# A change to a kernel

A Trainium2 kernel in raw Bass. Each change is traced through the code before it is run; then its result is given, and at the end why.

## The inputs

From the reference program:

~~~python
kernel_name = 'mk_seq_preln_d1_jaxref_r8_e2c8a8'
~~~

The reference program's inputs, by name, type and shape:

~~~text
L0_attn_x: float32 [8, 256, 128]
L0_attn_Wqkv: float32 [3072, 128]
L0_attn_bqkv: float32 [3072]
L0_attn_Wout: float32 [128, 1024]
L0_attn_bout: float32 [128]
L0_attn_rel_k_emb: float32 [129, 64]
L0_attn_rel_v_emb: float32 [129, 64]
L0_attn_alphas_raw: float32 [3, 16]
L0_ffn_base_w: float32 [128, 128]
L0_ffn_base_b: float32 [128]
L0_ffn_lora_A: float32 [128, 8]
L0_ffn_lora_B: float32 [8, 8, 128]
L0_ffn_router_w: float32 [8, 128]
L0_ffn_router_b: float32 [8]
~~~

## The kernel

This version passes the check below. Parts that the changes do not touch are left out, as marked.

~~~python
import numpy as np
import concourse.bass as bass
from concourse import mybir
from contextlib import ExitStack
def preln_attention_ffn(nc: bass.Bass, x_d, wqkv_d, bqkv_d, wout_d, bout_d, relk_d, relv_d, relvc_d, alphas_d,
                        wffn_d, bffn_d, lorab_d, out_d):
    f32, bf16 = mybir.dt.float32, mybir.dt.bfloat16
    ALU, ACT = mybir.AluOpType, mybir.ActivationFunctionType
    AX = mybir.AxisListType
    B, N, DIM = x_d.shape
    P = 128
    VOCAB, DH = relv_d.shape
    MAXREL = (VOCAB - 1) // 2
    NP = wqkv_d.shape[1] // (3 * P)
    ORDER = alphas_d.shape[1] // NP
    TOPK = 32
    ROUNDS = TOPK // 8
    SCALE = DH ** -0.5
    E_ = 8
    R_ = lorab_d.shape[0] // E_
    SCALING = 16 / R_
    EPS = 1e-5
    T = N // P
    TILES = B * T
    PAIRS = B * NP
    HEADS = 2 * PAIRS
    LOW = -3.0e38
    PENALTY = 1.0e30
    STEEP = 2.0 ** 64
    WIN = 192
    FILL = MAXREL - 1
    DYN = P + FILL
    ROW = 2 * DYN + P
    LEFT = MAXREL
    AROW = 2 * WIN + 2 * MAXREL
    FFN = DIM + E_ + R_
    DRING = 4
    band_d = [nc.dram_tensor(f"band_scratch{i}", (P, 2 * ROW), f32).ap() for i in range(2)]
    diag_d = [nc.dram_tensor(f"diag_scratch{i}", (P, AROW), f32).ap() for i in range(DRING)]
    ctx = ExitStack()
    with ctx:
        def sb(name, shape, dt=f32):
            return ctx.enter_context(nc.sbuf_tensor(name, shape, dt))
        def sem(name):
            return ctx.enter_context(nc.semaphore(name))
# ... lines 46 to 77 left out
        skew = [sb(f"skew{i}", [P, 2, T, WIN]) for i in range(2)]
        s_sb = [sb(f"s_sb{i}", [P, T, N]) for i in range(4)]
        top8 = [sb(f"top8_{i}", [P, T, TOPK]) for i in range(2)]
        work = [sb(f"work{t}", [P, 2, N]) for t in range(T)]
        pen = [sb(f"pen{i}", [P, T, N]) for i in range(2)]
        nmax = [sb(f"nmax{i}", [P, T]) for i in range(2)]
        limit = [sb(f"limit{i}", [P, T]) for i in range(2)]
        rsum = [sb(f"rsum{i}", [P, T]) for i in range(2)]
        rinv = [sb(f"rinv{i}", [P, T]) for i in range(2)]
        a_sb = [sb(f"a_sb{i}", [P, T, N]) for i in range(3)]
        aT = [sb(f"aT{i}", [P, 2, T, N]) for i in range(4)]
        clip = [sb(f"clip{i}", [P, 2, T, MAXREL]) for i in range(2)]
        diag = [sb(f"diag{i}", [P, 2, T, P]) for i in range(2)]
        diagT = [sb(f"diagT{i}", [P, 2, T, P]) for i in range(2)]
        r1T = [sb(f"r1T{i}", [P, N]) for i in range(3)]
# ... lines 93 to 105 left out
        def pb(name):
            return ctx.enter_context(nc.psum_tensor(name, [P, 512], f32))
# ... lines 108 to 116 left out
        relk_in, cols_in, w_in, w_in2, late_in, wout_in, ffn_in = (
            sem(n) for n in ("relk_in", "cols_in", "w_in", "w_in2", "late_in", "wout_in", "ffn_in"))
        made, scratch_zero = sem("made"), sem("scratch_zero")
        relk_done, cols_done, relv_done = sem("relk_done"), sem("cols_done"), sem("relv_done")
        alpha_exp, alpha_done, wk_done = sem("alpha_exp"), sem("alpha_done"), sem("wk_done")
# ... lines 122 to 124 left out
        p_ready, band_saved, band_filled = sem("p_ready"), sem("band_saved"), sem("band_filled")
        band_out = [sem(f"band_out{i}") for i in range(4)]
        skew_in = [sem(f"skew_in{i}") for i in range(4)]
        s_ready, s_saved, s_added = sem("s_ready"), sem("s_saved"), sem("s_added")
        top_step, nmax_done = sem("top_step"), sem("nmax_done")
        limit_done, ramp_done, pen_added = sem("limit_done"), sem("ramp_done"), sem("pen_added")
        exp_done, rinv_done, normed = sem("exp_done"), sem("rinv_done"), sem("normed")
        diag_out = [sem(f"diag_out{i}") for i in range(DRING)]
        diag_in = [sem(f"diag_in{i}") for i in range(DRING)]
        t_ready, t_saved = sem("t_ready"), sem("t_saved")
        g_ready, g_saved, clipped = sem("g_ready"), sem("g_saved"), sem("clipped")
        v_ready, v_saved = sem("v_ready"), sem("v_saved")
        r1_ready, r2_ready, r3_ready = sem("r1_ready"), sem("r2_ready"), sem("r3_ready")
# ... lines 138 to 148 left out
        def on(p):
            return 0 <= p < PAIRS
        def past(p):
            return min(p + 1, PAIRS)
        def reach(eng, semaphore, value):
            if value > 0:
                eng.wait_ge(semaphore, value)
        def ring(eng, semaphores, i):
            if i >= 0:
                eng.wait_ge(semaphores[i % len(semaphores)], 16 * (i // len(semaphores) + 1))
        SLOTS = range(-3, PAIRS + 4)
        MADE = 1 + 1 + 1 + 4 + 1 + 1 + 1
        DONE = TILES - T
        GROUPS = TILES // 4
        @block.sync
        def _(sp):
            for g in range(GROUPS):
                sp.dma_start(x_sb[:, 4 * g:4 * g + 4, :], x_d[2 * g:2 * g + 2].rearrange("b (t p) d -> p (b t) d", p=P)
                             ).then_inc(x_in[g], 16)
                if g == 0:
                    sp.dma_start(wqkv[:, 0:2, :], wqkv_d[:, 0:2 * 3 * P].rearrange("p (h c) -> p h c", h=2)).then_inc(w_in, 16)
            sp.dma_start(wqkv[:, 2:NP, :], wqkv_d[:, 2 * 3 * P:].rearrange("p (h c) -> p h c", h=NP - 2)).then_inc(w_in2, 16)
            sp.wait_ge(made, MADE)
            for i in range(2):
                dst = bass.AP(band_d[i].tensor, DYN, [[2 * ROW, P], [ROW, 2], [1, P]])
                sp.dma_start(dst, zeros[:, 0:2 * P].rearrange("p (h c) -> p h c", h=2)).then_inc(scratch_zero, 16)
            for dst, src in ((relvc[0:DH, :], relvc_d), (relvc[DH:P, :], relvc_d),
                             (relv[:, 0, :], relv_d[0:P, :]), (relv[:, 1, :], relv_d[1:VOCAB, :]),
# ... lines 177 to 179 left out
                             (al[DH:P], alphas_d[1:2, :].rearrange("o (h c) -> o h c", h=NP).to_broadcast([DH, NP, ORDER]))):
                sp.dma_start(dst, src).then_inc(late_in, 16)
            sp.wait_ge(scratch_zero, 16 * 2)
            def load_wout():
                for dst, src in ((wout[:], wout_d.rearrange("(h p) n -> p h n", p=P)), (bout[:], bout_d.to_broadcast([P, DIM]))):
                    sp.dma_start(dst, src).then_inc(wout_in, 16)
                for i in range(DRING):
                    dst = bass.AP(diag_d[i].tensor, 0, [[AROW, P], [LEFT + 2 * WIN, 2], [1, LEFT]])
                    sp.dma_start(dst, zeros[:, 0:2 * LEFT].rearrange("p (h c) -> p h c", h=2)).then_inc(scratch_zero, 16)
            def load_ffn():
                for dst, src in ((wffn[:], wffn_d), (bffn[:, 0:DIM + E_], bffn_d.to_broadcast([P, DIM + E_])),
                                 (lorab[0:E_ * R_, :], lorab_d), (lorab[E_ * R_:P, :], lorab_d)):
                    sp.dma_start(dst, src).then_inc(ffn_in, 16)
            def send_a(g):
                sp.wait_ge(normed, T * (g + 1))
                if g < DRING:
                    sp.wait_ge(scratch_zero, 16 * (2 + DRING))
                ring(sp, diag_in, g - DRING)
                src = bass.AP(a_sb[g % 3][:].tensor, 0, [[T * N, P], [N + MAXREL, T], [1, WIN]])
                dst = bass.AP(diag_d[g % DRING].tensor, LEFT, [[AROW, P], [WIN, T], [1, WIN]])
                sp.dma_start(dst, src).then_inc(diag_out[g % DRING], 16)
            def fetch_diagonals(g):
                p = g // 2
                ring(sp, diag_out, g)
                reach(sp, g_ready, p - 1)
                src = bass.AP(diag_d[g % DRING].tensor, 0, [[AROW + 1, P], [LEFT + WIN + 1, T], [1, P]])
                sp.dma_start(diag[p % 2][:, g % 2, :, :], src).then_inc(diag_in[g % DRING], 16)
            def slot(q):
                if on(q + 1):
                    p = q + 1
                    reach(sp, s_added, 2 * (p - 1))
                    for h in range(2):
                        ring(sp, band_out, 2 * p + h)
                        src = bass.AP(band_d[p % 2].tensor, h * ROW + P - 1, [[2 * ROW - 1, P], [DYN, T], [1, WIN]])
                        sp.dma_start(skew[p % 2][:, h, :, :], src).then_inc(skew_in[(2 * p + h) % 4], 16)
                if on(q - 1):
                    send_a(2 * q - 2)
                    fetch_diagonals(2 * q - 2)
                if on(q + 2):
                    p = q + 2
                    for h in range(2):
                        sp.wait_ge(band_filled, p + 1)
                        ring(sp, skew_in, 2 * p + h - 4)
                        dst = bass.AP(band_d[p % 2].tensor, h * ROW, [[2 * ROW, P], [DYN + P, T], [1, DYN]])
                        sp.dma_start(dst, band[p % 2][:, h, :].rearrange("p (t c) -> p t c", t=T)
                                     ).then_inc(band_out[(2 * p + h) % 4], 16)
                if on(q - 1):
                    send_a(2 * q - 1)
                    fetch_diagonals(2 * q - 1)
            for q in SLOTS:
                slot(q)
                if q == -1:
                    load_wout()
                if q == 2:
                    load_ffn()
            for i, (a, e) in enumerate(((0, 4), (4, B - 1), (B - 1, B))):
                sp.wait_ge(o_done, T * (i + 1))
                sp.dma_start(out_d[a:e].rearrange("b (t p) d -> p (b t) d", p=P), o_sb[:, T * a:T * e, :]).then_inc(out_sent, 16)
            sp.wait_ge(out_sent, 48)
        @block.gpsimd
        def _(pool):
            nc.gpsimd.memset(ones[:], 1.0).then_inc(made, 1)
            nc.gpsimd.memset(zeros[:], 0.0).then_inc(made, 1)
            pool.wait_ge(made, 2)
            nc.gpsimd.affine_select(out=ident[:], in_=ones[:], compare_op=ALU.is_equal, fill=0.0, base=0,
                                    pattern=[[-1, P]], channel_multiplier=1).then_inc(made, 1)
            for h in range(2):
                nc.gpsimd.affine_select(out=mask[:, h, 0, :], in_=ones[:, 0:MAXREL], compare_op=ALU.is_ge, fill=0.0,
                                        base=-1, pattern=[[1, MAXREL]], channel_multiplier=-1).then_inc(made, 1)
                nc.gpsimd.affine_select(out=mask[:, h, 1, :], in_=ones[:, 0:MAXREL], compare_op=ALU.is_ge, fill=0.0,
                                        base=-1 - MAXREL, pattern=[[-1, MAXREL]], channel_multiplier=1).then_inc(made, 1)
            pool.wait_ge(made, 7)
            nc.gpsimd.tensor_scalar(mask[:, :, 1, :], mask[:, :, 1, :], -1.0, 1.0, ALU.mult, ALU.mult).then_inc(made, 1)
            nc.gpsimd.memset(bffn[:, DIM + E_:FFN], 0.0).then_inc(made, 1)
            nc.gpsimd.memset(warm[:], 1.0).then_inc(made, 1)
            def add_skew(g):
                p = g // 2
                ring(pool, skew_in, g)
                pool.wait_ge(s_saved, g + 1)
                near = bass.AP(s_sb[g % 4][:].tensor, 0, [[T * N, P], [N + MAXREL, T], [1, WIN]])
                nc.gpsimd.tensor_tensor(near, near, skew[p % 2][:, g % 2, :, :], ALU.add).then_inc(s_added, 1)
            def negative_max(g):
                pool.wait_ge(top_step, 14 * g + 2)
                reach(pool, exp_done, T * (g - 1))
                nc.gpsimd.tensor_scalar(nmax[g % 2][:], top8[g % 2][:, :, 0], -1.0, 1.0, ALU.mult,
                                        ALU.mult).then_inc(nmax_done, 1)
            def scale_limit(g):
                pool.wait_ge(top_step, 14 * (g + 1))
                reach(pool, ramp_done, T * (g - 1))
                nc.gpsimd.tensor_scalar(limit[g % 2][:], top8[g % 2][:, :, TOPK - 1], STEEP, 1.0, ALU.mult,
                                        ALU.mult).then_inc(limit_done, 1)
            def fill_band(p):
                pool.wait_ge(band_saved, 2 * (p + 1))
                edges = bass.AP(band[p % 2][:].tensor, FILL, [[2 * T * DYN, P], [T * DYN, 2], [2 * P - 1, 2], [0, FILL]])
                beyond = bass.AP(band[p % 2][:].tensor, 0, [[2 * T * DYN, P], [T * DYN, 2], [FILL + 2 * P, 2], [1, FILL]])
                nc.gpsimd.tensor_scalar(beyond, edges, 1.0, 1.0, ALU.mult, ALU.mult).then_inc(band_filled, 1)
            def add_penalty(g):
                pool.wait_ge(ramp_done, T * (g + 1))
                nc.gpsimd.tensor_tensor(s_sb[g % 4][:], s_sb[g % 4][:], pen[g % 2][:], ALU.subtract).then_inc(pen_added, 1)
            def normalise(g):
                pool.wait_ge(rinv_done, g + 1)
                for t in range(T):
                    nc.gpsimd.tensor_scalar(a_sb[g % 3][:, t, :], a_sb[g % 3][:, t, :], rinv[g % 2][:, t:t + 1], 1.0,
                                            ALU.mult, ALU.mult).then_inc(normed, 1)
            def clip_block(p):
                pool.wait_ge(t_saved, 2 * p + 2)
                reach(pool, r1_ready, 2 * (p - 1))
                src = bass.AP(aT[p % 4][:].tensor, MAXREL, [[2 * T * N, P], [T * N, 2], [N + MAXREL, T], [1, MAXREL]])
                nc.gpsimd.tensor_tensor(clip[p % 2][:], src, mask[:], ALU.mult).then_inc(clipped, 1)
            def scale_wout(hp, a, e):
                pool.wait_ge(alpha_done, 1)
                pool.wait_ge(wout_in, 16 * 2)
                for i in range(a, e):
                    nc.gpsimd.tensor_scalar(wk[:, i, hp, :], wout[:, hp, :], al[:, hp, i:i + 1], 1.0, ALU.mult,
                                            ALU.mult).then_inc(wk_done, 1)
            def slot(q):
                if on(q - 1):
                    scale_limit(2 * q - 1)
                if on(q - 2):
                    clip_block(q - 2)
                if on(q):
                    negative_max(2 * q)
                if on(q - 1):
                    add_penalty(2 * q - 1)
                if on(q + 2):
                    fill_band(q + 2)
                if on(q):
                    add_skew(2 * q + 1)
                if on(q - 1):
                    normalise(2 * q - 1)
                if on(q):
                    scale_limit(2 * q)
                    negative_max(2 * q + 1)
                if 1 <= q <= NP:
                    scale_wout(q - 1, 0, 2)
                if on(q):
                    add_penalty(2 * q)
                if on(q + 1):
                    add_skew(2 * q + 2)
                if 1 <= q <= NP:
                    scale_wout(q - 1, 2, ORDER)
                if on(q):
                    normalise(2 * q)
            def add_base(i, a, e):
                pool.wait_ge(f_saved, e // T)
                if i == 2:
                    pool.wait_ge(z_done, 1)
                pool.wait_ge(y_done, e // T)
                nc.gpsimd.tensor_tensor(y_sb[:, a:e, :], y_sb[:, a:e, :], ffn[:, a:e, 0:DIM], ALU.add).then_inc(by_done, 1)
            for q in range(-3, PAIRS - 1):
                slot(q)
            q = PAIRS - 1
            scale_limit(2 * q - 1)
            clip_block(q - 2)
            negative_max(2 * q)
            add_penalty(2 * q - 1)
            add_skew(2 * q + 1)
            normalise(2 * q - 1)
            scale_limit(2 * q)
            negative_max(2 * q + 1)
            add_penalty(2 * q)
            normalise(2 * q)
            clip_block(q - 1)
            clip_block(q)
            for i, (a, e) in enumerate(((0, 4), (4, 8), (8, DONE), (DONE, TILES))):
                add_base(i, a, e)
        @block.scalar
        def _(act):
            for dst, src, semaphore in ((relk[0:DH, :], relk_d, relk_in), (relk[DH:P, :], relk_d, relk_in),
                                        (bqkv[:], bqkv_d.rearrange("p (h c) -> p h c", h=NP), cols_in)):
                act.dma_start(dst, src).then_inc(semaphore, 16)
            act.wait_ge(var_done, 1)
            nc.scalar.activation(std[:, 0:4], mv[:, 0:4, 1], ACT.Sqrt).then_inc(std_done, 1)
            def save_xnT(g):
                act.wait_ge(xnT_ready, g + 1)
                nc.scalar.copy(xnT[:, g * 4 * P:(g + 1) * 4 * P], ps_y[:]).then_inc(xnT_saved, 1)
            def save_aT(g):
                p = g // 2
                act.wait_ge(t_ready, g + 1)
                reach(act, r3_ready, 2 * (p - 3))
                nc.scalar.copy(aT[p % 4][:, g % 2, :, :].rearrange("p c n -> p (c n)"), ps_a[:]).then_inc(t_saved, 1)
            def ramp(g):
                act.wait_ge(limit_done, g + 1)
                reach(act, pen_added, g - 1)
                for t in range(T):
                    nc.scalar.activation(pen[g % 2][:, t, :], s_sb[g % 4][:, t, :], ACT.Relu, bias=limit[g % 2][:, t:t + 1],
                                         scale=-STEEP).then_inc(ramp_done, 1)
            def exponent(g):
                act.wait_ge(pen_added, g + 1)
                act.wait_ge(nmax_done, g + 1)
                reach(act, t_ready, g - 2)
                ring(act, diag_out, g - 3)
                reach(act, rinv_done, g - 1)
                for t in range(T):
                    nc.scalar.activation(a_sb[g % 3][:, t, :], s_sb[g % 4][:, t, :], ACT.Exp, bias=nmax[g % 2][:, t:t + 1],
                                         scale=1.0, accum_out=rsum[g % 2][:, t:t + 1]).then_inc(exp_done, 1)
            def save_queries(p):
                hp = p % NP
                if p == 0:
                    act.wait_ge(q0_ready, 1)
                else:
                    act.wait_ge(qk_ready, p + 1)
                reach(act, s_ready, 2 * (p - 2))
                nc.scalar.activation(q_sb[p % 3][:], ps_qk[:, 0:N], ACT.Identity, bias=bqkv[:, hp, 0:1],
                                     scale=1.0).then_inc(qk_saved, 1)
                if p == 0:
                    act.wait_ge(qk_ready, 1)
                ps_k = ps_a[:, 0:N] if p == 0 else ps_qk[:, N:2 * N]
                nc.scalar.activation(k_sb[p % 3][:], ps_k, ACT.Identity, bias=kcol[:, hp:hp + 1],
                                     scale=SCALE).then_inc(qk_saved, 1)
            def save_band(p):
                for h in range(2):
                    ring(act, band_out, 2 * p + h - 4)
                    act.wait_ge(p_ready, 2 * p + h + 1)
                    nc.scalar.copy(band[p % 2][:, h, FILL:FILL + 2 * P], ps_p[h][:, 0:2 * P]).then_inc(band_saved, 1)
            def save_scores(p):
                for h in range(2):
                    act.wait_ge(s_ready, 2 * p + h + 1)
                    reach(act, exp_done, T * (2 * p + h - 3))
                    nc.scalar.copy(s_sb[(2 * p + h) % 4][:].rearrange("p t n -> p (t n)"), ps_s[h][:]).then_inc(s_saved, 1)
            def save_diagonals(p):
                act.wait_ge(g_ready, p + 1)
                reach(act, r1_ready, 2 * (p - 1))
                nc.scalar.copy(diagT[p % 2][:].rearrange("p h t n -> p (h t n)"), ps_d[:]).then_inc(g_saved, 1)
            def save_values(p):
                act.wait_ge(v_ready, p + 1)
                reach(act, r1_ready, 2 * (p - 1))
                nc.scalar.copy(v_sb[p % 2][:].rearrange("p t d -> p (t d)"), ps_v[:, 0:N]).then_inc(v_saved, 1)
            def save_first(p):
                hp = p % NP
                act.wait_ge(r1_ready, 2 * p + 2)
                reach(act, proj_done, p - 2)
                for t in range(T):
                    nc.scalar.activation(r1T[p % 3][:, t * P:(t + 1) * P], ps_r1[:, t * P:(t + 1) * P], ACT.Identity,
                                         bias=rcol[:, hp, t:t + 1], scale=1.0).then_inc(r1_saved, 1)
            def save_second(p):
                act.wait_ge(r2_ready, 2 * p + 2)
                reach(act, proj_done, p - 1)
                nc.scalar.copy(r2T[p % 2][:], ps_r2[:, 0:N]).then_inc(r2_saved, 1)
            def save_third(p):
                act.wait_ge(r3_ready, 2 * p + 2)
                reach(act, proj_done, p - 1)
                nc.scalar.copy(r3T[p % 2][:], ps_r3[:, 0:N]).then_inc(r3_saved, 1)
            def save_rows(q):
                i = q - 2
                a, e = (0 if on(q - 2) else 1), (2 if on(q - 3) else 1)
                act.wait_ge(rows_ready, i + 1)
                reach(act, r2_ready, 2 * (i - 1))
                reach(act, r3_ready, 2 * (i - 2))
                nc.scalar.copy(rows[i % 2][:, a:e, :, :].rearrange("p r t d -> p (r t d)"),
                               ps_rows[:, a * N:e * N]).then_inc(rows_saved, 1)
            def slot(q):
                if on(q - 1):
                    ramp(2 * q - 1)
                if on(q + 3):
                    save_queries(q + 3)
                if on(q + 2):
                    save_band(q + 2)
                if on(q - 1):
                    exponent(2 * q - 1)
                    save_aT(2 * q - 2)
                if on(q - 2):
                    save_diagonals(q - 2)
                if on(q + 1):
                    save_scores(q + 1)
                if on(q):
                    ramp(2 * q)
                if on(q - 3):
                    save_second(q - 3)
                if on(q - 4):
                    save_third(q - 4)
                if on(q - 2):
                    save_first(q - 2)
                if on(q):
                    exponent(2 * q)
                if on(q - 1):
                    save_aT(2 * q - 1)
                    save_values(q - 1)
                if on(q - 2):
                    save_rows(q)
            def root(a, e):
                nc.scalar.activation(std[:, a:e], mv[:, a:e, 1], ACT.Sqrt).then_inc(std2_done, 1)
            def save_ynT(g, a, e):
                act.wait_ge(ynT_ready, g + 1)
                nc.scalar.copy(ynT[:, a * P:e * P], ps_x[g][:, 0:(e - a) * P]).then_inc(ynT_saved, 1)
            def gate_weights(i, a, e):
                act.wait_ge(lmax_done, i + 1)
                nc.scalar.activation(gate[:, a:e, :], gate[:, a:e, :], ACT.Exp).then_inc(gate_exp, 1)
            def save_zT(i, a, e):
                act.wait_ge(zT_ready, i + 1)
                nc.scalar.mul(zT[:, a:e, :].rearrange("p b n -> p (b n)"), ps_z[i][:, 0:(e - a) * P],
                              SCALING).then_inc(zT_saved, 1)
# ... lines 472 to 481 left out
            act.wait_ge(late_in, 16 * 8)
            nc.scalar.activation(al[:], al[:], ACT.Exp, scale=-1.0).then_inc(alpha_exp, 1)
            act.wait_ge(relv_done, 2 * T + 1)
            for q in range(0, PAIRS):
# ... lines 486 to 526 left out
        def _(dve):
            steps = [0]
            def own(ins):
                steps[0] += 1
                ins.then_inc(dve_p, 1)
                dve.wait_ge(dve_p, steps[0])
            def moments(a, e):
# ... lines 534 to 540 left out
                dve.wait_ge(row_stats, 2 * e)
                nc.vector.tensor_scalar(mv[:, a:e, 1], mv[:, a:e, 1], EPS, None, ALU.add).then_inc(var_done, 1)
            def normal_rows(a, e):
                own(nc.vector.reciprocal(rstd[:, a:e], std[:, a:e]))
                for i in range(a, e):
                    nc.vector.tensor_scalar(xn[:, i, :], x_sb[:, i, :], mv[:, i, 0:1], rstd[:, i:i + 1],
                                            ALU.subtract, ALU.mult).then_inc(xn_done, 1)
            moments(0, 4)
            dve.wait_ge(std_done, 1)
            normal_rows(0, 4)
            dve.wait_ge(relk_in, 32)
            own(nc.vector.tensor_scalar(relkt[:, 0, :], relk[:, 0:P], relk[:, P:VOCAB], None, ALU.subtract))
            nc.vector.tensor_scalar(relkt[:, 1, :], relk[:, 1:VOCAB], relk[:, 0:1], None, ALU.subtract).then_inc(relk_done, 1)
            dve.wait_ge(cols_in, 16)
            nc.vector.tensor_scalar(kcol[:], bqkv[:, :, 1], SCALE, None, ALU.mult).then_inc(cols_done, 1)
            moments(4, TILES)
            dve.wait_ge(std_done, 2)
            normal_rows(4, TILES)
            dve.wait_ge(late_in, 16 * 8)
            for t in range(T):
                nc.vector.tensor_scalar(rcol[:, :, t], bqkv[:, :, 2], relvc[:, t:t + 1], None, ALU.add).then_inc(relv_done, 1)
                nc.vector.tensor_tensor(relv[:, t, :], relv[:, t, :], edge[:, t, :], ALU.subtract).then_inc(relv_done, 1)
            nc.vector.tensor_tensor(clipv[:], edge[:, 1, :], edge[:, 0, :], ALU.subtract).then_inc(relv_done, 1)
            STEPS = T * (2 * ROUNDS - 1)
            def divide(g):
                dve.wait_ge(exp_done, T * (g + 1))
                reach(dve, normed, T * (g - 1))
                nc.vector.reciprocal(rinv[g % 2][:], rsum[g % 2][:]).then_inc(rinv_done, 1)
            def top(g):
                m, s = top8[g % 2], s_sb[g % 4]
                step = STEPS * g
                dve.wait_ge(s_added, g + 1)
                reach(dve, nmax_done, g - 1)
                reach(dve, limit_done, g - 1)
                for n in range(ROUNDS):
                    for t in range(T):
                        src = s[:, t, :] if n == 0 else work[t][:, (n - 1) % 2, :]
                        if n:
                            dve.wait_ge(top_step, step - T + 1)
                        nc.vector.max(m[:, t, 8 * n:8 * n + 8], src).then_inc(top_step, 1)
                        step += 1
                    if n < ROUNDS - 1:
                        for t in range(T):
                            src = s[:, t, :] if n == 0 else work[t][:, (n - 1) % 2, :]
                            dve.wait_ge(top_step, step - T + 1)
                            nc.vector.match_replace(work[t][:, n % 2, :], m[:, t, 8 * n:8 * n + 8], src,
                                                    LOW).then_inc(top_step, 1)
                            step += 1
                    if n == 2 and g > 0:
                        divide(g - 1)
            def add_projection(b):
                i = slice(T * b, T * (b + 1))
                dve.wait_ge(proj_done, NP * (b + 1))
                nc.vector.tensor_tensor(y_sb[:, i, :], ps_y[:, 0:T * DIM].rearrange("p (t c) -> p t c", t=T), y_sb[:, i, :],
                                        ALU.add).then_inc(y_done, 1)
            def row_moments(b):
                n = 2 * TILES + 2 * T * b
                dve.wait_ge(y_done, b + 1)
                for t in range(T):
                    nc.vector.bn_stats(stats[:, T * b + t, :], y_sb[:, T * b + t, :]).then_inc(row_stats, 1)
                for t in range(T):
                    dve.wait_ge(row_stats, n + t + 1)
                    nc.vector.bn_aggr(mv[:, T * b + t, :], stats[:, T * b + t, :]).then_inc(row_stats, 1)
            def mask_last(g):
                dve.wait_ge(top_step, STEPS * (g + 1))
                dve.wait_ge(pen_added, g - 1)
                for t in range(T):
                    own(nc.vector.tensor_scalar(pen[g % 2][:, t, :], s_sb[g % 4][:, t, :], top8[g % 2][:, t, TOPK - 1:TOPK],
                                                PENALTY, ALU.is_lt, ALU.mult))
                nc.vector.tensor_tensor(s_sb[g % 4][:], s_sb[g % 4][:], pen[g % 2][:], ALU.subtract).then_inc(pen_added, 1)
            def normalise_last(g):
                dve.wait_ge(rinv_done, g + 1)
                for t in range(T):
                    nc.vector.tensor_scalar(a_sb[g % 3][:, t, :], a_sb[g % 3][:, t, :], rinv[g % 2][:, t:t + 1], None,
                                            ALU.mult).then_inc(normed, 1)
            def second_normal(a, e):
                for i in range(a, e):
                    nc.vector.tensor_scalar(yn[:, i, :], y_sb[:, i, :], mv[:, i, 0:1], rstd[:, i:i + 1],
                                            ALU.subtract, ALU.mult).then_inc(yn_done, 1)
            def ready_variance(a, e):
                dve.wait_ge(row_stats, 2 * TILES + 2 * e)
                nc.vector.tensor_scalar(mv[:, a:e, 1], mv[:, a:e, 1], EPS, None, ALU.add).then_inc(y_stats, 1)
            def add_layer_bias(b):
                dve.wait_ge(f_ready, b + 1)
                nc.vector.tensor_tensor(ffn[:, T * b:T * (b + 1), :],
                                        ps_f[b][:, 0:T * FFN].rearrange("p (t c) -> p t c", t=T),
                                        bffn[:].unsqueeze(1).to_broadcast([P, T, FFN]), ALU.add).then_inc(f_saved, 1)
            def low_rank(i, a, e):
# ... lines 629 to 631 left out
                nc.vector.tensor_tensor(gate[:, a:e, :], ffn[:, a:e, DIM:DIM + E_],
                                        lmax[:, a:e].unsqueeze(2).to_broadcast([P, n, E_]), ALU.subtract).then_inc(lmax_done, 1)
                dve.wait_ge(gate_exp, i + 1)
                own(nc.vector.tensor_reduce(gsum[:, a:e], gate[:, a:e, :], AX.X, ALU.add))
# ... lines 636 to 638 left out
                nc.vector.tensor_tensor(z_sb[:, a:e, :, :], gbf[:, a:e, :].unsqueeze(3).to_broadcast([P, n, E_, R_]),
                                        ffn[:, a:e, DIM + E_:FFN].unsqueeze(2).to_broadcast([P, n, E_, R_]),
                                        ALU.mult).then_inc(z_done, 1)
            def send_rows(i, a, e):
                dve.wait_ge(by_done, (2, 3, 4)[i])
                for t in range(T):
                    dve.wait_ge(l_ready, T * i + t + 1)
                    nc.vector.tensor_tensor(o_sb[:, T * a + t:T * e:T, :],
                                            ps_l[T * i + t][:, 0:(e - a) * DIM].rearrange("p (i d) -> p i d", d=DIM),
                                            y_sb[:, T * a + t:T * e:T, :], ALU.add).then_inc(o_done, 1)
            for g in range(HEADS):
                top(g)
                if g == 0:
                    dve.wait_ge(alpha_exp, 1)
                    own(nc.vector.tensor_scalar(al[:], al[:], 1.0, None, ALU.add))
                    nc.vector.reciprocal(al[:], al[:]).then_inc(alpha_done, 1)
                q = g // 2
                if g == 2 * (PAIRS - 3):
                    ready_variance(0, DONE)
                if g % 2 == 0 and q >= NP + 4 and q % NP == 4:
                    add_projection(q // NP - 1)
                    row_moments(q // NP - 1)
            mask_last(HEADS - 1)
            dve.wait_ge(std2_done, 1)
            own(nc.vector.reciprocal(rstd[:, 0:DONE], std[:, 0:DONE]))
            second_normal(0, 4)
            divide(HEADS - 1)
            normalise_last(HEADS - 1)
            second_normal(4, DONE)
            dve.wait_ge(ffn_in, 64)
            for b in range(B - 1):
                add_layer_bias(b)
            low_rank(0, 0, DONE)
            add_projection(B - 1)
            row_moments(B - 1)
            dve.wait_ge(row_stats, 4 * TILES)
            nc.vector.tensor_scalar(mv[:, DONE:TILES, 1], mv[:, DONE:TILES, 1], EPS, None, ALU.add).then_inc(y_stats, 1)
            send_rows(0, 0, 4)
            dve.wait_ge(std2_done, 2)
# ... lines 678 to 684 left out
        def _(pe):
            mm, transpose = nc.tensor.matmul, nc.tensor.transpose
            def normal_columns(g):
                pe.wait_ge(xn_done, 4 * (g + 1))
                reach(pe, xnT_saved, g)
                for i in range(4):
                    last = transpose(ps_y[:, i * P:(i + 1) * P], xn[:, 4 * g + i, :], ident[:])
                last.then_inc(xnT_ready, 1)
            def attention_columns(g):
                pe.wait_ge(normed, T * (g + 1))
                reach(pe, t_saved, g)
                for c in range(T):
                    for t in range(T):
                        last = transpose(ps_a[:, c * N + t * P:c * N + (t + 1) * P],
                                         a_sb[g % 3][:, t, c * P:(c + 1) * P], ident[:])
                last.then_inc(t_ready, 1)
            def queries_and_keys(p):
                b, hp = divmod(p, NP)
                pe.wait_ge(xnT_saved, b // 2 + 1)
                if p == 0:
# ... lines 705 to 715 left out
            def values(p):
                b, hp = divmod(p, NP)
                pe.wait_ge(qk_saved, 2 * past(p + 4))
                reach(pe, v_saved, p)
                for c in range(T):
                    last = mm(ps_v[:, c * P:(c + 1) * P], xnT[:, b * N + c * P:b * N + (c + 1) * P],
                              wqkv[:, hp, 2 * P:3 * P], start=True, stop=True)
                last.then_inc(v_ready, 1)
            def relative_keys(p):
                pe.wait_ge(relk_done, 1)
                pe.wait_ge(qk_saved, 2 * p + 1)
                reach(pe, band_saved, 2 * p)
                reach(pe, r3_saved, p - 6)
                reach(pe, r2_saved, p - 5)
                for t in range(T):
                    for h in range(2):
                        d = slice(h * DH, (h + 1) * DH)
                        last = mm(ps_p[h][:, t * P:(t + 1) * P], q_sb[p % 3][d, t * P:(t + 1) * P], relkt[d, t, :],
                                  start=True, stop=True)
                        if t == T - 1:
                            last.then_inc(p_ready, 1)
            def scores(p):
                pe.wait_ge(qk_saved, 2 * p + 2)
                reach(pe, s_saved, 2 * p)
                for t in range(T):
                    for h in range(2):
                        d = slice(h * DH, (h + 1) * DH)
                        last = mm(ps_s[h][:, t * N:(t + 1) * N], q_sb[p % 3][d, t * P:(t + 1) * P], k_sb[p % 3][d, :],
                                  start=True, stop=True)
                        if t == T - 1:
                            last.then_inc(s_ready, 1)
            def diagonal_columns(p):
                for g in (2 * p, 2 * p + 1):
                    ring(pe, diag_in, g)
                reach(pe, rows_saved, p)
                for h in range(2):
                    for t in range(T):
                        last = transpose(ps_d[:, (h * T + t) * P:(h * T + t + 1) * P], diag[p % 2][:, h, t, :], ident[:])
                last.then_inc(g_ready, 1)
            def first_power(p):
                pe.wait_ge(v_saved, p + 1)
                pe.wait_ge(t_saved, 2 * p + 2)
                pe.wait_ge(g_saved, p + 1)
                pe.wait_ge(clipped, p + 1)
                for c in range(T):
                    for h in range(2):
                        d = slice(h * DH, (h + 1) * DH)
                        mm(ps_r1[d, 0:N], v_sb[p % 2][:, c, d], aT[p % 4][:, h, c, :], start=(c == 0), stop=False)
                for t in range(T):
                    for h in range(2):
                        d = slice(h * DH, (h + 1) * DH)
                        mm(ps_r1[d, t * P:(t + 1) * P], relv[:, t, :], diagT[p % 2][:, h, t, :], start=False, stop=False)
                for h in range(2):
                    d = slice(h * DH, (h + 1) * DH)
                    mm(ps_r1[d, MAXREL:MAXREL + P], clipv[:], clip[p % 2][:, h, :, :].rearrange("p t n -> p (t n)"),
                       start=False, stop=True).then_inc(r1_ready, 1)
            def next_power(ps, r, i, p, ready):
                for c in range(T):
                    for h in range(2):
                        d = slice(h * DH, (h + 1) * DH)
                        last = mm(ps[d, 0:N], r[:, i, c, d], aT[p % 4][:, h, c, :], start=(c == 0), stop=(c == T - 1))
                        if c == T - 1:
                            last.then_inc(ready, 1)
            def project(p):
                b, hp = divmod(p, NP)
                pe.wait_ge(wk_done, ORDER * min(p + 1, NP))
                pe.wait_ge(r1_saved, 2 * p + 2)
                pe.wait_ge(r2_saved, p + 1)
# ... lines 784 to 794 left out
            def second_power(p):
                pe.wait_ge(rows_saved, p + 1)
                pe.wait_ge(band_saved, 2 * past(p + 5))
                reach(pe, r2_saved, p)
                next_power(ps_r2, rows[p % 2], 0, p, r2_ready)
            def third_power(p):
                pe.wait_ge(rows_saved, p + 2)
                pe.wait_ge(band_saved, 2 * past(p + 6))
                reach(pe, r3_saved, p)
                next_power(ps_r3, rows[(p + 1) % 2], 1, p, r3_ready)
# ... lines 805 to 813 left out
            def slot(q):
                if on(q + 3):
                    queries_and_keys(q + 3)
                if on(q + 2):
                    relative_keys(q + 2)
                if on(q + 1):
                    scores(q + 1)
                if on(q - 1):
                    attention_columns(2 * q - 2)
                if on(q - 2):
                    diagonal_columns(q - 2)
                if on(q - 3):
                    second_power(q - 3)
                if on(q - 4):
                    third_power(q - 4)
                if on(q - 2):
                    first_power(q - 2)
                if on(q - 1):
                    attention_columns(2 * q - 1)
                    values(q - 1)
                if on(q - 4):
                    project(q - 4)
                if on(q - 2):
                    powers_back(q)
            def second_columns(g, a, e):
                pe.wait_ge(yn_done, e)
                reach(pe, ynT_saved, g - 1)
                for i in range(a, e):
                    last = transpose(ps_x[g][:, (i - a) * P:(i - a + 1) * P], yn[:, i, :], ident[:])
                last.then_inc(ynT_ready, 1)
            def layer(b):
                pe.wait_ge(ynT_saved, 4 if b < B - 1 else 5)
                reach(pe, f_saved, b - 1)
                for t in range(T):
                    i = b * T + t
                    last = mm(ps_f[b][:, t * FFN:(t + 1) * FFN], ynT[:, i * P:(i + 1) * P], wffn[:], start=True, stop=True)
                last.then_inc(f_ready, 1)
            def middle_columns(i, a, e):
                pe.wait_ge(z_done, 1 if e < B else 2)
                for b in range(a, e):
                    last = transpose(ps_z[i][:, (b - a) * P:(b - a + 1) * P],
                                     z_sb[:, T * b:T * (b + 1), :, :].rearrange("p t e r -> p (t e r)"), ident[:])
                last.then_inc(zT_ready, 1)
            def experts(i, a, e):
                pe.wait_ge(zT_saved, i + 1)
                for b in range(a, e):
                    for t in range(T):
                        z = slice(t * E_ * R_, (t + 1) * E_ * R_)
                        last = mm(ps_l[T * i + t][:, (b - a) * DIM:(b - a + 1) * DIM], zT[z, b, :], lorab[z, :],
                                  start=True, stop=True)
                        if b == e - 1:
                            last.then_inc(l_ready, 1)
            pe.wait_ge(made, MADE)
            normal_columns(0)
            queries_and_keys(0)
# ... lines 869 to 920 left out
def kernel(L0_attn_x, L0_attn_Wqkv, L0_attn_bqkv, L0_attn_Wout, L0_attn_bout, L0_attn_rel_k_emb,
# ... lines 922 to 949 left out
    for name, a in ins.items():
        a = np.ascontiguousarray(a)
        arrays[f"in_{name}"] = a
        args.append(nc.dram_tensor(f"in_{name}", a.shape, mybir.dt.from_np(a.dtype), kind="ExternalInput").ap())
    args.append(nc.dram_tensor("out_0", f["x"].shape, mybir.dt.float32, kind="ExternalOutput").ap())
# ... lines 955 to 958 left out
~~~

## The check

Each version is built for the chip and then run in the instruction-level simulator with its race detector on. The run must end, and the outputs must be finite and agree with the reference within bounds. A version can fail by a data race, a semaphore race, a deadlock, NaN or inf, wrong values, a read of memory that it has not written, or a refusal by the build. The simulator fills memory that was never written with NaN and refuses most reads of bytes that still belong to an earlier tile.

## Change 1, to the kernel above

~~~diff
--- before.py
+++ after.py
@@ -82,8 +82,9 @@
         pen = [sb(f"pen{i}", [P, T, N]) for i in range(2)]
         nmax = [sb(f"nmax{i}", [P, T]) for i in range(2)]
         limit = [sb(f"limit{i}", [P, T]) for i in range(2)]
-        rsum = [sb(f"rsum{i}", [P, T]) for i in range(2)]
-        rinv = [sb(f"rinv{i}", [P, T]) for i in range(2)]
+        rsum = [sb(f"rsum{i}", [P, 2, T]) for i in range(2)]
+        rinv = [sb(f"rinv{i}", [P, 2, T]) for i in range(2)]
+        minus = sb("minus", [P, 2, T])
         a_sb = [sb(f"a_sb{i}", [P, T, N]) for i in range(3)]
         aT = [sb(f"aT{i}", [P, 2, T, N]) for i in range(4)]
         clip = [sb(f"clip{i}", [P, 2, T, MAXREL]) for i in range(2)]
@@ -157,7 +158,7 @@
             if i >= 0:
                 eng.wait_ge(semaphores[i % len(semaphores)], 16 * (i // len(semaphores) + 1))
         SLOTS = range(-3, PAIRS + 4)
-        MADE = 1 + 1 + 1 + 4 + 1 + 1 + 1
+        MADE = 1 + 1 + 1 + 4 + 1 + 1 + 1 + 1
         DONE = TILES - T
         GROUPS = TILES // 4
         @block.sync
@@ -212,9 +213,6 @@
                         ring(sp, band_out, 2 * p + h)
                         src = bass.AP(band_d[p % 2].tensor, h * ROW + P - 1, [[2 * ROW - 1, P], [DYN, T], [1, WIN]])
                         sp.dma_start(skew[p % 2][:, h, :, :], src).then_inc(skew_in[(2 * p + h) % 4], 16)
-                if on(q - 1):
-                    send_a(2 * q - 2)
-                    fetch_diagonals(2 * q - 2)
                 if on(q + 2):
                     p = q + 2
                     for h in range(2):
@@ -224,8 +222,10 @@
                         sp.dma_start(dst, band[p % 2][:, h, :].rearrange("p (t c) -> p t c", t=T)
                                      ).then_inc(band_out[(2 * p + h) % 4], 16)
                 if on(q - 1):
-                    send_a(2 * q - 1)
-                    fetch_diagonals(2 * q - 1)
+                    for g in (2 * q - 2, 2 * q - 1):
+                        send_a(g)
+                    for g in (2 * q - 2, 2 * q - 1):
+                        fetch_diagonals(g)
             for q in SLOTS:
                 slot(q)
                 if q == -1:
@@ -252,6 +252,8 @@
             nc.gpsimd.tensor_scalar(mask[:, :, 1, :], mask[:, :, 1, :], -1.0, 1.0, ALU.mult, ALU.mult).then_inc(made, 1)
             nc.gpsimd.memset(bffn[:, DIM + E_:FFN], 0.0).then_inc(made, 1)
             nc.gpsimd.memset(warm[:], 1.0).then_inc(made, 1)
+            nc.gpsimd.memset(minus[:], -1.0).then_inc(made, 1)
+            pool.wait_ge(made, MADE)
             def add_skew(g):
                 p = g // 2
                 ring(pool, skew_in, g)
@@ -276,20 +278,26 @@
             def add_penalty(g):
                 pool.wait_ge(ramp_done, T * (g + 1))
                 nc.gpsimd.tensor_tensor(s_sb[g % 4][:], s_sb[g % 4][:], pen[g % 2][:], ALU.subtract).then_inc(pen_added, 1)
+            def reciprocals(p, h):
+                pool.wait_ge(exp_done, T * (2 * p + h))
+                reach(pool, normed, T * 2 * (p - 1))
+                nc.gpsimd.tensor_tensor(rinv[p % 2][:, 0:h, :], rsum[p % 2][:, 0:h, :], minus[:, 0:h, :],
+                                        ALU.pow).then_inc(rinv_done, 1)
             def normalise(g):
-                pool.wait_ge(rinv_done, g + 1)
-                for t in range(T):
-                    nc.gpsimd.tensor_scalar(a_sb[g % 3][:, t, :], a_sb[g % 3][:, t, :], rinv[g % 2][:, t:t + 1], 1.0,
+                p = g // 2
+                pool.wait_ge(rinv_done, p + 1)
+                for t in range(T):
+                    nc.gpsimd.tensor_scalar(a_sb[g % 3][:, t, :], a_sb[g % 3][:, t, :], rinv[p % 2][:, g % 2, t:t + 1], 1.0,
                                             ALU.mult, ALU.mult).then_inc(normed, 1)
             def clip_block(p):
                 pool.wait_ge(t_saved, 2 * p + 2)
                 reach(pool, r1_ready, 2 * (p - 1))
                 src = bass.AP(aT[p % 4][:].tensor, MAXREL, [[2 * T * N, P], [T * N, 2], [N + MAXREL, T], [1, MAXREL]])
                 nc.gpsimd.tensor_tensor(clip[p % 2][:], src, mask[:], ALU.mult).then_inc(clipped, 1)
-            def scale_wout(hp, a, e):
+            def scale_wout(hp):
                 pool.wait_ge(alpha_done, 1)
                 pool.wait_ge(wout_in, 16 * 2)
-                for i in range(a, e):
+                for i in range(ORDER):
                     nc.gpsimd.tensor_scalar(wk[:, i, hp, :], wout[:, hp, :], al[:, hp, i:i + 1], 1.0, ALU.mult,
                                             ALU.mult).then_inc(wk_done, 1)
             def slot(q):
@@ -306,20 +314,19 @@
                 if on(q):
                     add_skew(2 * q + 1)
                 if on(q - 1):
-                    normalise(2 * q - 1)
+                    reciprocals(q - 1, 2)
                 if on(q):
                     scale_limit(2 * q)
                     negative_max(2 * q + 1)
-                if 1 <= q <= NP:
-                    scale_wout(q - 1, 0, 2)
+                if on(q - 1):
+                    normalise(2 * q - 2)
+                    normalise(2 * q - 1)
                 if on(q):
                     add_penalty(2 * q)
                 if on(q + 1):
                     add_skew(2 * q + 2)
                 if 1 <= q <= NP:
-                    scale_wout(q - 1, 2, ORDER)
-                if on(q):
-                    normalise(2 * q)
+                    scale_wout(q - 1)
             def add_base(i, a, e):
                 pool.wait_ge(f_saved, e // T)
                 if i == 2:
@@ -334,10 +341,13 @@
             negative_max(2 * q)
             add_penalty(2 * q - 1)
             add_skew(2 * q + 1)
-            normalise(2 * q - 1)
+            reciprocals(q - 1, 2)
             scale_limit(2 * q)
             negative_max(2 * q + 1)
+            normalise(2 * q - 2)
+            normalise(2 * q - 1)
             add_penalty(2 * q)
+            reciprocals(q, 1)
             normalise(2 * q)
             clip_block(q - 1)
             clip_block(q)
@@ -369,10 +379,10 @@
                 act.wait_ge(nmax_done, g + 1)
                 reach(act, t_ready, g - 2)
                 ring(act, diag_out, g - 3)
-                reach(act, rinv_done, g - 1)
+                reach(act, rinv_done, g // 2 - 1)
                 for t in range(T):
                     nc.scalar.activation(a_sb[g % 3][:, t, :], s_sb[g % 4][:, t, :], ACT.Exp, bias=nmax[g % 2][:, t:t + 1],
-                                         scale=1.0, accum_out=rsum[g % 2][:, t:t + 1]).then_inc(exp_done, 1)
+                                         scale=1.0, accum_out=rsum[g // 2 % 2][:, g % 2, t:t + 1]).then_inc(exp_done, 1)
             def save_queries(p):
                 hp = p % NP
                 if p == 0:
@@ -437,7 +447,6 @@
                     save_band(q + 2)
                 if on(q - 1):
                     exponent(2 * q - 1)
-                    save_aT(2 * q - 2)
                 if on(q - 2):
                     save_diagonals(q - 2)
                 if on(q + 1):
@@ -448,6 +457,8 @@
                     save_second(q - 3)
                 if on(q - 4):
                     save_third(q - 4)
+                if on(q - 1):
+                    save_aT(2 * q - 2)
                 if on(q - 2):
                     save_first(q - 2)
                 if on(q):
@@ -562,10 +573,9 @@
                 nc.vector.tensor_tensor(relv[:, t, :], relv[:, t, :], edge[:, t, :], ALU.subtract).then_inc(relv_done, 1)
             nc.vector.tensor_tensor(clipv[:], edge[:, 1, :], edge[:, 0, :], ALU.subtract).then_inc(relv_done, 1)
             STEPS = T * (2 * ROUNDS - 1)
-            def divide(g):
+            def divide_last(g):
                 dve.wait_ge(exp_done, T * (g + 1))
-                reach(dve, normed, T * (g - 1))
-                nc.vector.reciprocal(rinv[g % 2][:], rsum[g % 2][:]).then_inc(rinv_done, 1)
+                nc.vector.reciprocal(rinv[g // 2 % 2][:, g % 2, :], rsum[g // 2 % 2][:, g % 2, :]).then_inc(rinv_done, 1)
             def top(g):
                 m, s = top8[g % 2], s_sb[g % 4]
                 step = STEPS * g
@@ -586,8 +596,6 @@
                             nc.vector.match_replace(work[t][:, n % 2, :], m[:, t, 8 * n:8 * n + 8], src,
                                                     LOW).then_inc(top_step, 1)
                             step += 1
-                    if n == 2 and g > 0:
-                        divide(g - 1)
             def add_projection(b):
                 i = slice(T * b, T * (b + 1))
                 dve.wait_ge(proj_done, NP * (b + 1))
@@ -609,9 +617,10 @@
                                                 PENALTY, ALU.is_lt, ALU.mult))
                 nc.vector.tensor_tensor(s_sb[g % 4][:], s_sb[g % 4][:], pen[g % 2][:], ALU.subtract).then_inc(pen_added, 1)
             def normalise_last(g):
-                dve.wait_ge(rinv_done, g + 1)
-                for t in range(T):
-                    nc.vector.tensor_scalar(a_sb[g % 3][:, t, :], a_sb[g % 3][:, t, :], rinv[g % 2][:, t:t + 1], None,
+                dve.wait_ge(rinv_done, PAIRS + 1)
+                for t in range(T):
+                    nc.vector.tensor_scalar(a_sb[g % 3][:, t, :], a_sb[g % 3][:, t, :],
+                                            rinv[g // 2 % 2][:, g % 2, t:t + 1], None,
                                             ALU.mult).then_inc(normed, 1)
             def second_normal(a, e):
                 for i in range(a, e):
@@ -662,7 +671,7 @@
             dve.wait_ge(std2_done, 1)
             own(nc.vector.reciprocal(rstd[:, 0:DONE], std[:, 0:DONE]))
             second_normal(0, 4)
-            divide(HEADS - 1)
+            divide_last(HEADS - 1)
             normalise_last(HEADS - 1)
             second_normal(4, DONE)
             dve.wait_ge(ffn_in, 64)
@@ -818,14 +827,14 @@
                     relative_keys(q + 2)
                 if on(q + 1):
                     scores(q + 1)
-                if on(q - 1):
-                    attention_columns(2 * q - 2)
                 if on(q - 2):
                     diagonal_columns(q - 2)
                 if on(q - 3):
                     second_power(q - 3)
                 if on(q - 4):
                     third_power(q - 4)
+                if on(q - 1):
+                    attention_columns(2 * q - 2)
                 if on(q - 2):
                     first_power(q - 2)
                 if on(q - 1):
~~~

### Trace

1. Hunks in order.
 - `rsum`, `rinv`: two copies of `[P, 2, T]`, indexed by pair; new `minus`.
 - `MADE`: ten becomes eleven.
 - SP slot: `send_a`/`fetch_diagonals` for both heads of pair q-1 now stand behind the band write; both sends precede both fetches.
 - Pool: `memset(minus)`, a wait on `made`, a new `reciprocals(p, h)` with `ALU.pow`; `normalise` reads by pair; `scale_wout` becomes one call; the slot and tail are reordered.
 - ACT: `exponent` waits `rinv_done` by pair and accumulates into the pair buffer; `save_aT(2q-2)` moves behind `save_third`.
 - DVE: `divide` leaves `top`; `divide_last` and `normalise_last` use the pair layout, the latter waiting for `PAIRS + 1`.
 - PE: `attention_columns(2q-2)` moves behind `third_power`.

2. Is `made` counted right? Pool increments it for ones, zeros, ident, four masks, the mask scale, bffn, warm and minus: 2+1+4+1+1+1+1 = 11. `MADE` sums to 11. The inner waits on 2 and 7 come before the later increments are issued. `minus` is written before `pool.wait_ge(made, MADE)` and first read after it, so that question is settled. Space grows by a few dozen bytes per partition.

3. Operands of `reciprocals`: `rinv[p % 2][:, 0:h, :]`, `rsum[...]` and `minus[:, 0:h, :]` are all f32 SBUF of shape `[P, h, 2]`. GpSimd may read and write SBUF. rsum is a sum of exponentials of values less their maximum, so it is positive and the power -1 is finite. The Trainium skill does not say whether `pow` exists for this engine; nothing printed makes it illegal. The accumulator output is a `[P, 1]` column, as before.

4. Can rsum be overwritten early? Pair p uses `rsum[p % 2]`, last read by `reciprocals(p-2, 2)`, which brings `rinv_done` to p-1. `exponent` waits `reach(act, rinv_done, g // 2 - 1)`, which is p-1. For g=4, p=2, the wait is for 1, pair 0 read. For g=0..3 there is no prior reader. Closed by that line.

5. Can rinv be overwritten early? `reciprocals(p, h)` waits `normed` at T*2*(p-1), all heads through 2p-3, which are the readers of pair p-2. `normalise(g)` waits `rinv_done >= p+1`, so the Pool read after write is fenced too.
 `divide_last` has lost the `normed` wait. It writes half 1 of the last pair's copy, earlier read by `normalise(HEADS-5)`. It waits on `exp_done` of the last head, whose `exponent` waits `t_ready >= HEADS-3`; that includes `attention_columns(HEADS-4)`, which waited for `normed` through head HEADS-4. Thus the old reader has finished. Ordered transitively.

6. a_sb has three copies and both heads of a pair are now normalised late. `exponent(2q)` reuses the copy of head 2q-3: `reach(act, t_ready, 2q-2)` covers its transpose and `ring(act, diag_out, 2q-3)` its DMA. Both belong to slot q-1 of PE and SP. Live copies are 2q-2, 2q-1 and 2q, exactly three. `exponent(2q-1)` needs head 2q-4, also slot q-1. No wait points forward.

7. Deadlock, slot q=1. Pool: `scale_limit(1)`, `negative_max(2)`, `add_penalty(1)` after `ramp(1)`, `fill_band(3)` after ACT `save_band(3)`, `add_skew(3)`, then `reciprocals(0, 2)` waiting for `exp_done` 4.
 ACT reaches `exponent(1)` after `ramp(1)`, `save_queries(4)`, `save_band(3)`; it needs `pen_added` 2 and `nmax_done` 2, both earlier on Pool. It proceeds.
 Then ACT does `save_scores(2)`, `ramp(2)` needing `limit_done` 3: Pool issues `scale_limit(2)` after the reciprocals. Next `negative_max(3)`, `normalise(0)`, `normalise(1)`, `add_penalty(2)`. `save_aT(0)` needs `t_ready` 1, hence `normalise(0)`, which waits on nothing behind that save.

8. A middle slot, q=5. PE before `attention_columns(8)`: `diagonal_columns(3)` needs `diag_in` for 6 and 7, SP slot 4, and `rows_saved` 3, ACT slot 4. `second_power(2)` needs `rows_saved` 3 and `band_saved` for pair 7, which ACT does before `exponent(9)`. `third_power(1)` needs `rows_saved` 3.
 ACT before `save_aT(8)`: `save_diagonals(3)`, `save_scores(6)` needing `exp_done` through head 9 (just done), `save_second(2)`, `save_third(1)`; their PE producers now all precede `attention_columns(8)`. The two queues agree. `first_power(3)` still follows `save_diagonals(3)` and `clip_block(3)`.

9. SP: slot 5 first fetches skew 6, then writes band 7 (`band_filled` 8, Pool `fill_band(7)` before the reciprocals), then sends 8 and 9. `add_skew(12)` needs only the skew fetch at the front. `send_a(9)` waits `diag_in` of head 5, fetched two slots earlier. Both fetches wait `g_ready` 3, PE slot 4. The `diag_d` ring of four holds: a write waits for the previous fetch of that copy. `fetch_diagonals(g+4)` waits `g_ready` p+1, so `diag` and its semaphore cannot run ahead of `diagonal_columns(p)`.

10. Does removing `divide` from DVE drop an order someone used? `top` never touched rsum or rinv; its other waits stand. Its top8 copies are protected by `nmax_done` and `limit_done`, s_sb by `exp_done`.

11. The tail. `rinv_done` now has two incrementers: Pool `reciprocals(q, 1)` makes PAIRS, DVE `divide_last` makes PAIRS+1. Could the DVE increment meet `normalise(2q)`'s wait for PAIRS? `divide_last` needs the last head's exponent, after `exponent(2q)` on ACT; between them no printed wait demands `reciprocals(q, 1)`. The ACT tail is left out, so whether `save_aT(2q)` comes between is unknown. DVE additionally does `second_normal(0, 4)` first, and the Pool op is tiny and ready as soon as `exponent(2q)` ends. On a normal schedule Pool increments first. This remains a possible semaphore race rather than a certain one.
 `normalise_last` waits for both increments, so its own count is unambiguous.

12. PSUM: ps_a is still guarded by `t_saved` on PE and `t_ready` on ACT. The bank layout and parts of project, queries_and_keys and powers_back are left out; printed cross-bank waits such as `band_saved` and `rows_saved` are untouched. `wk_done` totals ORDER per hp by slot hp+1, ahead of `project` at slot 4.

13. Weighing: buffers, counts and queue orders close. The remaining doubts are the shared `rinv_done` in the tail and `pow` on GpSimd. The riskiest new access is ACT's write of rsum for pair p, closed by `reach(act, rinv_done, g // 2 - 1)`. The forecast is a pass, with a semaphore race in the tail as the leading alternative.

Verdict before the run: it passes the check (chance of passing: 69 in 100).

### Result

The version failed with a semaphore race.

~~~text
SemaphoreRace: Activation (I-7902) waits for semaphore $147 pen_added >= 127, which can be met by Pool (I-3880) (incremented it to 127) and also by DVE (I-11879) (incremented it to 128): on hardware the wait may pass after either.
~~~

## Trying a fix

The message has Activation waiting for `pen_added` 127: `exponent(126)`, so HEADS is 128. Pool's `add_penalty(126)` makes 127; DVE's `mask_last(127)` makes 128 after waiting only for 126. Formerly `divide(126)` inside `top(127)` waited for `exp_done` of head 126, which put `mask_last` behind Activation's wait. The change removed that call, and step 10 missed the order. DVE must increment after that wait or after Pool's 127; waiting for `g` in `mask_last` supplies the latter without bringing `divide` back. `divide_last` may have the same slip: no printed line puts its 65th `rinv_done` behind Pool's 64th or behind the wait in `normalise(126)`. Waiting there for `normed` through head 126 orders that, and DVE's `normed` increments too.

~~~diff
--- before.py
+++ after.py
@@ -575,4 +575,5 @@
             STEPS = T * (2 * ROUNDS - 1)
             def divide_last(g):
+                dve.wait_ge(normed, T * g)
                 dve.wait_ge(exp_done, T * (g + 1))
                 nc.vector.reciprocal(rinv[g // 2 % 2][:, g % 2, :], rsum[g // 2 % 2][:, g % 2, :]).then_inc(rinv_done, 1)
@@ -612,5 +613,5 @@
             def mask_last(g):
                 dve.wait_ge(top_step, STEPS * (g + 1))
-                dve.wait_ge(pen_added, g - 1)
+                dve.wait_ge(pen_added, g)
                 for t in range(T):
                     own(nc.vector.tensor_scalar(pen[g % 2][:, t, :], s_sb[g % 4][:, t, :], top8[g % 2][:, t, TOPK - 1:TOPK],
~~~

DVE's `pen_added` increment now follows Pool's 127, and its `rinv_done` and `normed` increments follow `normalise(126)`. Neither wait closes a cycle in printed code: `add_penalty(126)` needs `top(126)`, `negative_max(127)` needs the start of `top(127)`, and `normalise(126)` needs `exponent(126)`; DVE issues all its part earlier. The counts are reachable before DVE adds its own. What remains is a second fault hidden by the first, in the left-out Activation or PE tail, or in `pow`. Chance of passing: 80 in 100.

The patched version passed the check.

The run confirms that the two waits together clear the race; it was in the simulator, not on a chip. The patch cures the fault. It holds all of `mask_last` behind `add_penalty(126)`, where a wait before its last subtraction would do, giving up that overlap. The wait for `normed` was not tested alone, so the run does not show that it was needed.

## Why change 1 failed

A wait for at least a count is safe from an increment that it did not count if that increment is ordered after the wait or after the increments counted. That is settled from the tools' source. Before the change the first order held, through the wait for `exp_done` in `divide`; the patch supplies the second.

A chip could be harmed (not run): if DVE counts first, ACT may read `s_sb[126 % 4]` before or while Pool subtracts the penalty. The overview page of the Trainium skill says that engines synchronize only through semaphores.

The trace in hindsight. Step 10 went wrong. It asked whether removing `divide` dropped an order and answered that "`top` never touched rsum or rinv; its other waits stand." It looked at the data `divide` used, not at what its `exp_done` wait held back later on DVE. No step visited `mask_last`.

Step 11 asked the right question, but only of `rinv_done`, and then leaned on "On a normal schedule Pool increments first", which is no ordering. The message does not name that pair, and an order for it may lie in the Activation tail that is left out. The patched version orders it by a printed wait in `divide_last`.

Step 13 carried the error of step 10 into the verdict: "buffers, counts and queue orders close" was false, because the count of `pen_added` in the tail did not close. Its leading alternative, a semaphore race in the tail, was the right kind of fault on a different semaphore. Its other doubt, `pow` on GpSimd, did not stop the patched version from passing the check.

To carry over. When a change deletes a block containing a wait, list every later increment on that engine the wait held back. For each semaphore with two incrementing engines, check that the later engine's increment still follows either each wait meant for the earlier one or the increments which that wait counts.
